# Cross-attention with low-rank weight updates, then a top-two mixture of experts

A Trainium2 kernel in raw Bass, and a series of changes to it. Each change is traced through the code, then its result is given.

The kernel runs in phases: prepare builds split weights and zeroes the slot buffer, attend computes attention per batch, project adds the residual and normalises, experts runs the gated feed-forward, and combine gathers and weights the results. Each phase gives every engine that it uses its own program, and counting semaphores order them; loops on the engines compute the awaited counts from the trip number. In experts, Pool scatters token rows into the DRAM buffer `slots` by `pos`, and each expert then takes whole steps of 256 rows. Expert weights pass through the two-slot stage `raw` into two halves of W1 and W2, refilled by Pool while PE uses the other half. Step results go through the two-slot buffer `y` to DRAM, and combine adds two gathered rows per token to x2.

## The inputs

The reference program's inputs, by name, type and shape:

~~~text
x: float32 [8, 224, 512]
ctx_768: float32 [8, 750, 384]
L0_xattn_Wq: float32 [512, 1024]
L0_xattn_Wk: float32 [384, 1024]
L0_xattn_Wv: float32 [384, 1024]
L0_xattn_Wo: float32 [1024, 512]
L0_xattn_bo: float32 [512]
L0_xattn_q_down: float32 [512, 32]
L0_xattn_q_up: float32 [32, 1024]
L0_xattn_q_alpha: float32 [1]
L0_xattn_k_down: float32 [384, 32]
L0_xattn_k_up: float32 [32, 1024]
L0_xattn_k_alpha: float32 [1]
L0_xattn_v_down: float32 [384, 32]
L0_xattn_v_up: float32 [32, 1024]
L0_xattn_v_alpha: float32 [1]
L0_xattn_o_down: float32 [1024, 32]
L0_xattn_o_up: float32 [32, 512]
L0_xattn_o_alpha: float32 [1]
L0_xattn_Wk_ipa: float32 [384, 1024]
L0_xattn_Wv_ipa: float32 [384, 1024]
L0_ffn_w_gate: float32 [512, 8]
L0_ffn_c_fc: float32 [8, 512, 1536]
L0_ffn_c_proj: float32 [8, 768, 512]
~~~

## The kernel

This version passes the check below. Parts that the changes do not touch are left out, as marked.

~~~python
from contextlib import ExitStack
import numpy as np
import concourse.bass as bass
from concourse import mybir
F32 = mybir.dt.float32
F32R = mybir.dt.float32r
I32 = mybir.dt.int32
U32 = mybir.dt.uint32
ALU = mybir.AluOpType
ACT = mybir.ActivationFunctionType
AX = mybir.AxisListType
B, N, D = 8, 224, 512
CTX, CD = 750, 384
IPA = 4
HEADS, DH = 16, 64
ID = HEADS * DH
RANK = 32
SCALE = DH ** -0.5
EPS = 1e-5
P = 128
QT, TQ = 2, 112
NT = B * QT
PAIRS = HEADS // 2
XC, CC = D // P, CD // P
KH, KHP = CTX // 2, CTX // 2 + 1
ORG = KH - 2
KC, KCN = 125, 6
VG, VH = 4, 4
E, F = 8, 768
FC = F // P
GROUPS = 8 + 3 * PAIRS + KCN * VG
SUB = 128
STEP = 2 * SUB
TOKENS = B * N
MAXSTEPS = (2 * TOKENS + E * (STEP - 1)) // STEP
KMAX = -(-TOKENS // STEP)
ROOM = MAXSTEPS + KMAX + 1
def prepare(nc, dram, const):
    wq_h, wq_l, wk_h, wk_l, wv_h, wv_l, ident, kipa, rstd, mean = (
        const[k] for k in ("wq_h", "wq_l", "wk_h", "wk_l", "wv_h", "wv_l", "ident", "kipa", "rstd", "mean"))
    with ExitStack() as ctx:
        def sb(name, shape, dt=F32):
            return ctx.enter_context(nc.sbuf_tensor(name, shape, dt))
        def sem(name):
            return ctx.enter_context(nc.semaphore(name))
# ... lines 46 to 65 left out
        ps_down = ctx.enter_context(nc.psum_tensor("ps_down", [RANK, 12, P], F32))
        ps_w = ctx.enter_context(nc.psum_tensor("ps_w", [P, 2, 512], F32))
        ps_i = ctx.enter_context(nc.psum_tensor("ps_i", [P, 512], F32))
        ps_v = ctx.enter_context(nc.psum_tensor("ps_v", [B * IPA, 2, 512], F32))
# ... lines 70 to 99 left out
        def _(sp):
            for i, (k, c0, n) in enumerate((("q", 0, XC), ("k", XC, CC), ("v", XC + CC, CC))):
                sp.dma_start(down[:, c0:c0 + n, :], dram[f"{k}_down"].rearrange("(c p) r -> p c r", p=P)).then_inc(small_loaded, 16)
                sp.dma_start(up[:, i, :], dram[f"{k}_up"]).then_inc(small_loaded, 16)
                sp.dma_start(alpha[:, i:i + 1], dram[f"{k}_alpha"].rearrange("(a o) -> a o", o=1).to_broadcast((P, 1))).then_inc(small_loaded, 16)
            for k in "kqv":
                sp.dma_start(raw[k][:], dram[f"W{k}"].rearrange("(c p) n -> p c n", p=P)).then_inc(w_loaded[k], 16)
            for b in range(B):
                sp.dma_start(ictx[b * IPA:(b + 1) * IPA, :], dram["ctx"][b, CTX - IPA:CTX, :]).then_inc(ipa_loaded, 16)
            sp.dma_start(wki[:], dram["Wk_ipa"].rearrange("(c p) n -> p c n", p=P)).then_inc(ipa_loaded, 16)
            sp.dma_start(wvi[:], dram["Wv_ipa"].rearrange("(c p) n -> p c n", p=P)).then_inc(ipa_loaded, 16)
            sp.wait_ge(consts_done, 1)
            rows = dram["slots"].rearrange("(s p) d -> p s d", p=P)
            half = ROOM * STEP // P // 2
            sp.dma_start(rows[:, 0:half], zero[:].rearrange("p (o d) -> p o d", o=1).to_broadcast((P, half, D))).then_inc(zeroed, 16)
            sp.dma_start(rows[:, half:2 * half], zero[:].rearrange("p (o d) -> p o d", o=1).to_broadcast((P, half, D))).then_inc(zeroed, 16)
            sp.wait_ge(prep_done, 3)
            sp.dma_start(dram["vipa"], vipa[:].rearrange("p h d -> p (h d)")).then_inc(vipa_stored, 16)
            sp.wait_ge(vipa_stored, 16)
            sp.wait_ge(zeroed, 32)
        @block.gpsimd
        def _(pool):
            nc.gpsimd.memset(ones[:], 1.0).then_inc(ident_done, 1)
            nc.gpsimd.memset(zero[:], 0.0).then_inc(consts_done, 1)
            pool.wait_ge(ident_done, 1)
            nc.gpsimd.affine_select(out=ident[:], in_=ones[:], compare_op=ALU.is_equal, fill=0.0, base=0,
                                    pattern=[[-1, P]], channel_multiplier=1).then_inc(ident_done, 1)
        @block.scalar
        def _(act):
            with act.Fori(0, B // 2) as two:
                b = two * 2
                for i in range(2):
                    act.wait_ge(bn_done, b * QT)
                    act.dma_start(xb[:, i], dram["x_pq"][bass.ds(b + i, 1)].rearrange("o p t d -> (o p) t d")).then_inc(x_loaded[i], 16)
            act.wait_ge(down_turned, 1)
            nc.scalar.copy(downT[:], ps_down[:, 0:XC + 2 * CC, :]).then_inc(down_copied, 1)
            for i, (k, c, n, _, s, _) in enumerate(pieces):
                act.wait_ge(eff_done, i + 1)
                nc.scalar.activation(split[k][0][:, c, n * 512:n * 512 + 512], raw[k][:, c, n * 512:n * 512 + 512],
                                     ACT.Copy, scale=s).then_inc(high_done, 1)
            act.wait_ge(kipa_done, 1)
            nc.scalar.copy(kipa[:, :, 0, :], ps_i[:, 0:PAIRS * B * IPA].rearrange("p (s j) -> p s j", s=PAIRS)).then_inc(kipa_h, 1)
            act.wait_ge(vipa_done, 1)
            nc.scalar.copy(vipa_h[:], ps_v[:].rearrange("p n (h d) -> p (n h) d", d=DH)).then_inc(vipa_hd, 1)
            act.wait_ge(aggr_done, NT + 1)
            nc.scalar.activation(std[:], mv[:, :, 1], ACT.Sqrt, bias=eps[:, 0:1]).then_inc(std_done, 1)
        @block.vector
        def _(dve):
            nc.vector.memset(eps[:], EPS).then_inc(aggr_done, 1)
            with dve.Fori(0, B // 2) as two:
                b = two * 2
                for i in range(2):
                    dve.wait_ge(x_loaded[i], b * 8 + 16)
                    for q in range(QT):
                        nc.vector.bn_stats(bn[:, bass.ds(b * QT + (i * QT + q), 1), :].rearrange("p o s -> p (o s)"), xb[:, i, q, :]).then_inc(bn_done, 1)
            dve.wait_ge(bn_done, NT)
            for n in range(NT):
                nc.vector.bn_aggr(mv[:, n, :], bn[:, n, :]).then_inc(aggr_done, 1)
            dve.wait_ge(small_loaded, 9 * 16)
            nc.vector.tensor_scalar(alpha_r[:], alpha[:], 1.0 / RANK, None, ALU.mult).then_inc(stats_done, 1)
            dve.wait_ge(stats_done, 1)
            for i, (k, c, n, _, s, j) in enumerate(pieces):
# ... lines 162 to 185 left out
        def _(pe):
            pe.wait_ge(ident_done, 2)
            pe.wait_ge(small_loaded, 9 * 16)
            for c in range(XC + 2 * CC):
                mm = nc.tensor.transpose(ps_down[:, c, :], down[:, c, :], ident[:])
            mm.then_inc(down_turned, 1)
            pe.wait_ge(down_copied, 1)
            for i, (k, c, n, dc, _, j) in enumerate(pieces):
                if i >= 2:
                    pe.wait_ge(eff_done, i - 1)
                nc.tensor.matmul(ps_w[:, i % 2, :], downT[:, dc, :], up[:, j, n * 512:n * 512 + 512],
                                 start=True, stop=True).then_inc(lora_done, 1)
            pe.wait_ge(ipa_loaded, (B + 2) * 16)
            for c in range(CC):
                mm = nc.tensor.transpose(ps_i[:, c * B * IPA:(c + 1) * B * IPA], ictx[:, c * P:(c + 1) * P], ident[0:B * IPA, 0:B * IPA])
            mm.then_inc(ictx_turned, 1)
            pe.wait_ge(ictx_copied, 1)
            for s in range(PAIRS):
                for c in range(CC):
                    mm = nc.tensor.matmul(ps_i[:, s * B * IPA:(s + 1) * B * IPA], wki[:, c, s * P:(s + 1) * P], ictxT[:, c, :],
                                          start=(c == 0), stop=(c == CC - 1))
            mm.then_inc(kipa_done, 1)
            for n in range(2):
                for c in range(CC):
                    mm = nc.tensor.matmul(ps_v[:, n, :], ictxT[:, c, :], wvi[:, c, n * 512:n * 512 + 512],
                                          start=(c == 0), stop=(c == CC - 1))
            mm.then_inc(vipa_done, 1)
# ... lines 213 to 231 left out
def attend(nc, dram, const):
    wq_h, wq_l, wk_h, wk_l, wv_h, wv_l, ident, kipa, rstd, mean = (
        const[k] for k in ("wq_h", "wq_l", "wk_h", "wk_l", "wv_h", "wv_l", "ident", "kipa", "rstd", "mean"))
    with ExitStack() as ctx:
        def sb(name, shape, dt=F32):
            return ctx.enter_context(nc.sbuf_tensor(name, shape, dt))
        def psum(name, shape):
            return ctx.enter_context(nc.psum_tensor(name, shape, F32))
        def sem(name):
            return ctx.enter_context(nc.semaphore(name))
# ... lines 242 to 246 left out
        K = sb("K", [P, 2, 2, 2, KHP], F32R)
        Q = sb("Q", [P, 2, 2, 2, N], F32R)
        V = sb("V", [KC, 2, KCN, VH, 2 * DH], F32R)
# ... lines 250 to 286 left out
        def group_no(b, n, ahead):
            return b * GROUPS + (n + GROUPS * ahead)
        def each_batch(engine, first, body):
            first()
            with engine.Fori(0, B - 1) as b:
                body(b, False)
            body(B - 1, True)
        @block.sync
        def _(sp):
            def load_ctx(b):
                src = dram["ctx"][b] if isinstance(b, int) else dram["ctx"][bass.ds(b, 1)].rearrange("o k d -> (o k) d")
                for h in range(2):
                    t0 = h * ORG
# ... lines 300 to 304 left out
            def load_x(b):
                src = dram["x_pq"][b] if isinstance(b, int) else dram["x_pq"][bass.ds(b, 1)].rearrange("o p t d -> (o p) t d")
                sp.dma_start(x_raw[:], src).then_inc(x_loaded, 16)
            def load_vipa(b, g):
                src = dram["vipa"].rearrange("(b h j) n -> b j h n", h=2, j=2)
                src = src[b] if isinstance(b, int) else src[bass.ds(b, 1)].rearrange("o j h n -> (o j) h n")
                sp.dma_start(vipa[:], src[:, :, g * VH * 2 * DH:(g + 1) * VH * 2 * DH]).then_inc(vipa_loaded, 16)
            def store(b, s):
                sp.wait_ge(out_done, b * HEADS + (2 * s + 2))
                dst = dram["oT"][s * P:(s + 1) * P]
                dst = dst[:, b, :] if isinstance(b, int) else dst[:, bass.ds(b, 1), :].rearrange("p o n -> p (o n)")
                sp.dma_start(dst, oT[:, s % 2, :]).then_inc(out_stored[s % 2], 16)
            def first():
                load_ctx(0)
                load_x(0)
                load_vipa(0, 0)
            def body(b, last):
                for s in range(PAIRS):
                    if s in (0, 2, 4):
                        g = s // 2 + 1
                        sp.wait_ge(vipa_used, b * VG + g)
                        load_vipa(b, g)
                    if s == 1 and not last:
                        sp.wait_ge(group_ready, group_no(b, 6, 0))
                        load_ctx(b + 1)
                        sp.wait_ge(x_normed, b + 1)
                        load_x(b + 1)
                    if s == 6 and not last:
                        sp.wait_ge(vipa_used, b * VG + VG)
                        load_vipa(b + 1, 0)
                    store(b, s)
            each_batch(sp, first, body)
            for i in range(2):
                sp.wait_ge(out_stored[i], 16 * B * PAIRS // 2)
        @block.gpsimd
        def _(pool):
            nc.gpsimd.memset(Q[:].bitcast(F32), 0.0).then_inc(cleared, 1)
            nc.gpsimd.memset(one[:], 1.0).then_inc(cleared, 1)
            for p in range(2):
                nc.gpsimd.memset(ctxT[p][:, :, :, KH:KHP].bitcast(F32), 0.0).then_inc(cleared, 1)
            def kipa_columns(b, n, s, ahead):
                pool.wait_ge(group_ready, group_no(b, n + 1, ahead))
                j0 = b * IPA + ahead * IPA
                src = kipa[:, s, :, bass.ds(j0, IPA)] if not isinstance(j0, int) else kipa[:, s, :, j0:j0 + IPA]
                nc.gpsimd.tensor_copy(K[:, s % 2, :, :, 0:2],
                                      src.bitcast(F32).rearrange("p l (h j) -> p l h j", h=2)).then_inc(kipa_ready, 1)
            def vipa_rows(b, n, g, ahead):
                pool.wait_ge(group_done, group_no(b, n + 1, ahead))
                pool.wait_ge(vipa_loaded, 16 * (b * VG + (g + ahead * VG + 1)))
                nc.gpsimd.tensor_tensor(V[0:2, g % 2, 0:4:3].rearrange("p c h d -> p c (h d)"), vipa[:],
                                        one[:].rearrange("p (o u) -> p o u", o=1).to_broadcast((2, 2, VH * 2 * DH)), ALU.mult).then_inc(vipa_used, 1)
            def normalise(b, k):
                pool.wait_ge(rsum_ready, b * HEADS + (k + 1))
                for q in range(QT):
                    p = prob[:, k % 2, q]
                    nc.gpsimd.tensor_tensor(p[:, :, 0:2], p[:, :, 0:2], rsum[:, k % 2, q, 1:2].rearrange("p (o u) -> p o u", o=1).to_broadcast((TQ, 2, 2)), ALU.mult)
                    last = nc.gpsimd.tensor_scalar(p[:, :, 2:KH], p[:, :, 2:KH], rsum[:, k % 2, q, 0:1], 1.0, ALU.mult, ALU.mult)
                last.then_inc(prob_ready, 1)
            def groups(b, todo, ahead):
                for n, what in todo:
                    if what[0] == "k" and what[2] == 0:
                        kipa_columns(b, n, what[1], ahead)
                    if what[0] == "v" and what[2] == KCN - 1:
                        vipa_rows(b, n, what[1], ahead)
            def first():
                pool.wait_ge(cleared, 4)
                groups(0, prologue, 0)
                normalise(0, 0)
            def body(b, last):
                for k in range(HEADS):
                    groups(b, per_head[k], 0)
                    if not last:
                        groups(b, after.get(k, []), 1)
                    if k + 1 < HEADS:
                        normalise(b, k + 1)
                    elif not last:
                        normalise(b + 1, 0)
            each_batch(pool, first, body)
# ... lines 383 to 385 left out
        def _(act):
# ... lines 387 to 415 left out
            def turned_part(b, k, j):
                act.wait_ge(turned, b * HEADS * 3 + (k * 3 + j + 1))
                nc.scalar.copy(pT[0][:, 2 * j:2 * j + 2, :].rearrange("p c n -> p (c n)"), ps_t[0:KC, (k * 3 + j) % 2, 0:2 * N]).then_inc(turned_high, 1)
            def first():
                act.wait_ge(cleared, 4)
                high(0, prologue, 0)
                exponentials(0, 0, 0)
                exponentials(0, 0, 1)
# ... lines 424 to 445 left out
        def _(dve):
# ... lines 447 to 485 left out
            def out_part(b, k):
                s = k // 2
                if k % 2 == 0:
                    dve.wait_ge(out_stored[s % 2], b * (16 * PAIRS // 2) + 16 * (s // 2))
                dve.wait_ge(out_low, b * HEADS + (k + 1))
                nc.vector.tensor_tensor(oT[k % 2 * DH:(k % 2 + 1) * DH, s % 2, :], ps_o[0:DH, 0:N], low_o[:, k % 2, :], ALU.add).then_inc(out_done, 1)
            def turned_part(b, k, j):
                dve.wait_ge(turned_high, b * HEADS * 3 + (k * 3 + j + 1))
                nc.vector.tensor_tensor(pT[1][:, 2 * j:2 * j + 2, :].rearrange("p c n -> p (c n)"), ps_t[0:KC, (k * 3 + j) % 2, 0:2 * N],
                                        pT[0][:, 2 * j:2 * j + 2, :].rearrange("p c n -> p (c n)").bitcast(F32), ALU.subtract).then_inc(turned_done, 1)
            def first():
                norm_x(0)
                dve.wait_ge(cleared, 4)
# ... lines 499 to 528 left out
        def _(pe):
            passes = ((0, 0), (1, 0), (0, 1))
            def project(b, todo, ahead):
                for n, what in todo:
# ... lines 533 to 562 left out
                    mm.then_inc(group_ready, 1)
            def score(b, k, q, first=False):
                s = k // 2
                if k % 2 == 0 and q == 0:
                    n = 11 if s == 0 else next(n for n, w in per_head[2 * s - 2] if w[0] == "q") + 1
                    pe.wait_ge(group_done, group_no(b, n, 0))
                    pe.wait_ge(kipa_ready, b * PAIRS + (s + 1))
                if not first:
                    pe.wait_ge(exp_done, scores_unit(b, k, q) - 1)
# ... lines 572 to 587 left out
            def values(b, k):
# ... lines 589 to 594 left out
                mm.then_inc(out_ready, 1)
            def first():
                pe.wait_ge(cleared, 4)
                project(0, prologue, 0)
                score(0, 0, 0, True)
                score(0, 0, 1, True)
# ... lines 601 to 621 left out
def project(nc, dram, const):
    ident, logits = const["ident"], const["logits"]
    OC = ID // P
    with ExitStack() as ctx:
        def sb(name, shape, dt=F32):
            return ctx.enter_context(nc.sbuf_tensor(name, shape, dt))
        def psum(name, shape):
            return ctx.enter_context(nc.psum_tensor(name, shape, F32))
        def sem(name):
            return ctx.enter_context(nc.semaphore(name))
# ... lines 632 to 685 left out
        def _(sp):
            sp.dma_start(down[:], dram["o_down"].rearrange("(c p) r -> p c r", p=P)).then_inc(small_loaded, 16)
            sp.dma_start(up[:], dram["o_up"]).then_inc(small_loaded, 16)
            sp.dma_start(alpha[:, 0:1], dram["o_alpha"].rearrange("(a o) -> a o", o=1).to_broadcast((P, 1))).then_inc(small_loaded, 16)
            sp.dma_start(wo[:], dram["Wo"].rearrange("(c p) n -> p c n", p=P)).then_inc(wo_loaded, 16)
            sp.dma_start(bo[:], dram["bo"].rearrange("(o d) -> o d", o=1).to_broadcast((TQ, D))).then_inc(small_loaded, 16)
            sp.dma_start(wg[:], dram["w_gate"].rearrange("(c p) e -> p c e", p=P)).then_inc(small_loaded, 16)
            def load(b, i):
                sp.dma_start(o_raw[:, i], dram["oT"].rearrange("(c p) b n -> p c b n", p=P)[:, :, bass.ds(b, 1), :].rearrange("p c o n -> p c (o n)")).then_inc(in_loaded[i], 16)
                sp.dma_start(x_in[:, i], dram["x_pq"][bass.ds(b, 1)].rearrange("o p t d -> (o p) t d")).then_inc(in_loaded[i], 16)
            load(0, 0)
            load(1, 1)
            with sp.Fori(0, B // 2 - 1) as two:
                for i in range(2):
                    sp.wait_ge(x2_done, two * 4 + QT * (i + 1))
                    load(two * 2 + (2 + i), i)
        @block.gpsimd
        def _(pool):
            pool.wait_ge(small_loaded, 5 * 16)
            with pool.Fori(0, B // 2) as two:
                for i in range(2):
                    pool.wait_ge(in_loaded[i], two * 32 + 32)
                    for q in range(QT):
                        nc.gpsimd.tensor_tensor(x_in[:, i, q], x_in[:, i, q], bo[:], ALU.add).then_inc(x2_partial, 1)
        @block.scalar
        def _(act):
            act.wait_ge(down_turned, 1)
            nc.scalar.copy(downT[:, 0:4], ps_w[0:RANK, 0].rearrange("r (c p) -> r c p", p=P))
            nc.scalar.copy(downT[:, 4:8], ps_w[0:RANK, 1].rearrange("r (c p) -> r c p", p=P)).then_inc(down_copied, 1)
            for c in range(OC):
                act.wait_ge(eff_done, c + 1)
                nc.scalar.copy(wo_h[:, c], wo[:, c]).then_inc(high_done, 1)
            def turned_copy(two, i):
                for q in range(QT):
                    T = two * 4 + (2 * i + q)
                    act.wait_ge(xn_turned, T + 1)
                    nc.scalar.copy(xnT[:, q], ps_t[:, q, 0:XC * TQ].rearrange("p (c t) -> p c t", c=XC)).then_inc(xn_copied, 1)
            def batch(two, i):
                act.wait_ge(in_loaded[i], two * 32 + 32)
                act.wait_ge(projected, two * 4 + 2 * i)
                for q in range(QT):
                    nc.scalar.copy(o_h[:, q], o_raw[:, i, :, q * TQ:(q + 1) * TQ]).then_inc(o_high, 1)
                for q in range(QT):
                    T = two * 4 + (2 * i + q)
                    act.wait_ge(var_done, T + 1)
                    nc.scalar.activation(std[:, q:q + 1], mv[:, q, 1:2], ACT.Sqrt, bias=eps[:, 0:1]).then_inc(std_done, 1)
                turned_copy(two, i)
                act.wait_ge(x2_done, two * 4 + QT * (i + 1))
                act.dma_start(dram["x2"][bass.ds(two * 2 + i, 1)].rearrange("o p t d -> (o p) t d"), x2[:, i]).then_inc(x2_stored[i], 16)
                act.wait_ge(xn_done, two * 4 + QT * (i + 1))
                act.dma_start(dram["xn2"][bass.ds(two * 2 + i, 1)].rearrange("o p t d -> (o p) t d"), xn[:, i]).then_inc(xn_stored[i], 16)
            with act.Fori(0, B // 2) as two:
                for i in range(2):
                    batch(two, i)
            for i in range(2):
                act.wait_ge(x2_stored[i], 16 * B // 2)
                act.wait_ge(xn_stored[i], 16 * B // 2)
        @block.vector
        def _(dve):
            nc.vector.memset(eps[:], EPS).then_inc(eps_set, 1)
            dve.wait_ge(small_loaded, 5 * 16)
            nc.vector.tensor_scalar(alpha[:, 1:2], alpha[:, 0:1], 1.0 / RANK, None, ALU.mult).then_inc(eps_set, 1)
            dve.wait_ge(eps_set, 2)
            dve.wait_ge(wo_loaded, 16)
            for c in range(OC):
                dve.wait_ge(lora_done, c + 1)
                nc.vector.scalar_tensor_tensor(out=wo[:, c], in0=ps_w[:, c % 2, :], scalar=alpha[:, 1:2], in1=wo[:, c],
                                               op0=ALU.mult, op1=ALU.add).then_inc(eff_done, 1)
                dve.wait_ge(high_done, c + 1)
                nc.vector.tensor_tensor(wo_l[:, c], wo[:, c], wo_h[:, c].bitcast(F32), ALU.subtract).then_inc(low_done, 1)
            with dve.Fori(0, B // 2) as two:
                for i in range(2):
                    for q in range(QT):
                        T = two * 4 + (2 * i + q)
                        dve.wait_ge(o_high, T + 1)
                        nc.vector.tensor_tensor(o_l[:, q], o_raw[:, i, :, q * TQ:(q + 1) * TQ], o_h[:, q].bitcast(F32), ALU.subtract).then_inc(o_split, 1)
                    dve.wait_ge(x2_stored[i], two * 16)
                    for q in range(QT):
                        T = two * 4 + (2 * i + q)
                        dve.wait_ge(projected, T + 1)
                        dve.wait_ge(x2_partial, T + 1)
                        nc.vector.tensor_tensor(x2[:, i, q], ps_o[:, q, :], x_in[:, i, q], ALU.add).then_inc(x2_done, 1)
                        dve.wait_ge(x2_done, T + 1)
                        nc.vector.bn_stats(bn[:, q], x2[:, i, q]).then_inc(stats, 1)
                        dve.wait_ge(stats, T + 1)
                        dve.sem_inc(passed, 1)
                        nc.vector.bn_aggr(mv[:, q], bn[:, q]).then_inc(var_done, 1)
                        dve.wait_ge(std_done, T + 1)
                        nc.vector.reciprocal(rstd[:, q:q + 1], std[:, q:q + 1]).then_inc(rstd_done, 1)
                        dve.wait_ge(rstd_done, T + 1)
                        dve.wait_ge(xn_stored[i], two * 16)
                        nc.vector.tensor_scalar(xn[:, i, q], x2[:, i, q], mv[:, q, 0:1], rstd[:, q:q + 1], ALU.subtract, ALU.mult).then_inc(xn_done, 1)
                    for q in range(QT):
                        T = two * 4 + (2 * i + q)
                        dve.wait_ge(gated, T + 1)
                        nc.vector.tensor_copy(logits[:, bass.ds(T, 1), :].rearrange("p o e -> p (o e)"), ps_l[:, q, 0:E]).then_inc(logits_done, 1)
        @block.tensor
        def _(pe):
            pe.wait_ge(small_loaded, 5 * 16)
            for c in range(OC):
                mm = nc.tensor.transpose(ps_w[0:RANK, c // 4, c % 4 * P:(c % 4 + 1) * P], down[:, c], ident[:])
            mm.then_inc(down_turned, 1)
            pe.wait_ge(down_copied, 1)
            for c in range(OC):
                if c >= 2:
                    pe.wait_ge(eff_done, c - 1)
                nc.tensor.matmul(ps_w[:, c % 2, :], downT[:, c], up[:], start=True, stop=True).then_inc(lora_done, 1)
            pe.wait_ge(low_done, OC)
            with pe.Fori(0, B // 2) as two:
                for i in range(2):
                    for q in range(QT):
                        T = two * 4 + (2 * i + q)
                        pe.wait_ge(o_split, T + 1)
                        for n, (c, (a, m)) in enumerate((c, p) for c in range(OC) for p in ((0, 0), (1, 0), (0, 1))):
                            mm = nc.tensor.matmul(ps_o[:, q, :], (o_h, o_l)[a][:, q, c], (wo_h, wo_l)[m][:, c], start=(n == 0), stop=(n == 3 * OC - 1))
                        mm.then_inc(projected, 1)
                    for q in range(QT):
                        T = two * 4 + (2 * i + q)
                        pe.wait_ge(xn_done, T + 1)
                        for c in range(XC):
                            mm = nc.tensor.transpose(ps_t[:, q, c * TQ:(c + 1) * TQ], xn[:, i, q, c * P:(c + 1) * P], ident[0:TQ, 0:TQ])
                        mm.then_inc(xn_turned, 1)
                    for q in range(QT):
                        T = two * 4 + (2 * i + q)
                        pe.wait_ge(xn_copied, T + 1)
                        for c in range(XC):
                            mm = nc.tensor.matmul(ps_l[:, q, 0:E], xnT[:, q, c], wg[:, c], start=(c == 0), stop=(c == XC - 1))
                        mm.then_inc(gated, 1)
def experts(nc, dram, const):
    ident, logits, pos, weight = (const[k] for k in ("ident", "logits", "pos", "weight"))
    with ExitStack() as ctx:
        def sb(name, shape, dt=F32):
            return ctx.enter_context(nc.sbuf_tensor(name, shape, dt))
        def psum(name, shape):
            return ctx.enter_context(nc.psum_tensor(name, shape, F32))
        def sem(name):
            return ctx.enter_context(nc.semaphore(name))
# ... lines 823 to 831 left out
        RING = 2 * 2 * FC * SUB // D
# ... lines 833 to 887 left out
        PIECES = XC + FC * D // (2 * F)
        def piece_src(e, c):
            w1 = dram["c_fc"].rearrange("e (c p) f -> e c p f", p=P)
            w2 = dram["c_proj"].rearrange("e (h c p) d -> e h p c d", p=P, h=2)
            if c < XC:
                return w1[e, c] if isinstance(e, int) else w1[bass.ds(e, 1), c].rearrange("o p f -> (o p) f")
            return w2[e, c - XC] if isinstance(e, int) else w2[bass.ds(e, 1), c - XC].rearrange("o p c d -> (o p) c d")
        def stage(i, c):
            return raw[:, i] if c < XC else raw[:, i].rearrange("p (c d) -> p c d", d=D)
        def piece_dst(buf, part, c):
            if c < XC:
                return W1[:, buf, part, c]
            h = (c - XC) * (FC // 2)
            return W2[:, buf, part, h:h + FC // 2].rearrange("p c d -> p (c d)")
        def each_step(engine, body):
            engine.wait_ge(table_ready, 1)
            with engine.Fori(0, E // 2) as pair:
                for buf in range(2):
                    e = pair * 2 + buf
                    n = engine.value_load(table[0:1, bass.ds(e, 1)], min_val=1, max_val=KMAX)
                    first = engine.value_load(table[0:1, bass.ds(e + E, 1)], min_val=0, max_val=MAXSTEPS - 1)
                    with engine.Fori(0, n) as j:
                        body(buf, first + j, e)
        @block.sync
        def _(sp):
            for c in range(PIECES):
                if c >= 2:
                    sp.wait_ge(w0_ready, c - 1)
                sp.dma_start(stage(c % 2, c), piece_src(0, c)).then_inc(raw_loaded[c % 2], 16)
            for n in range(NT):
                if n >= RING:
                    sp.wait_ge(scattered[n % RING], 32 * (n // RING))
                sp.dma_start(rows[:, n % RING], dram["xn2"][n // QT, :, n % QT]).then_inc(rows_loaded[n % RING], 16)
            for i in range(RING):
                sp.wait_ge(scattered[i], 32 * len(range(i, NT, RING)))
            slots = dram["slots"].rearrange("(g s p) d -> g p s d", s=2, p=P)
            ys = dram["slots"].rearrange("(g s p) d -> g s p d", s=2, p=P)
            def load(g):
                sp.dma_start(xg[:], slots[bass.ds(g, 1)].rearrange("o p s d -> (o p) s d")).then_inc(x_loaded, 16)
            load(0)
            sp.wait_ge(turned, 2)
            load(1)
            def body(buf, g, e):
                sp.wait_ge(y_done, g * 2 + 1)
                sp.dma_start(ys[bass.ds(g, 1), 0].rearrange("o p d -> (o p) d"), y[:, 0]).then_inc(y_stored[0], 16)
                sp.wait_ge(turned, g * 6 + 6)
                load(g + 2)
                sp.wait_ge(y_done, g * 2 + 2)
                sp.dma_start(ys[bass.ds(g, 1), 1].rearrange("o p d -> (o p) d"), y[:, 1]).then_inc(y_stored[1], 16)
            each_step(sp, body)
            steps = sp.value_load(table[0:1, 2 * E - 1:2 * E], min_val=0, max_val=MAXSTEPS - 1) \
                + sp.value_load(table[0:1, E - 1:E], min_val=1, max_val=KMAX)
            sp.wait_ge(x_loaded, steps * 16 + 32)
            for i in range(2):
                sp.wait_ge(y_stored[i], steps * 16)
            sp.sem_inc(ended, 1)
        @block.gpsimd
        def _(pool):
            nc.gpsimd.memset(ones[:], 1.0).then_inc(const_set, 1)
            pool.wait_ge(const_set, 1)
            nc.gpsimd.affine_select(out=tri[:], in_=ones[:], compare_op=ALU.is_gt, fill=0.0, base=0,
                                    pattern=[[1, TQ]], channel_multiplier=-1).then_inc(tri_set, 1)
            pool.wait_ge(table_ready, 1)
            for n in range(NT):
                pool.wait_ge(rows_loaded[n % RING], 16 * (n // RING + 1))
                for j in range(2):
                    nc.gpsimd.indirect_dma_start(out=dram["slots"], out_offset=bass.IndirectOffsetOnAxis(ap=pos[:, j, n:n + 1], axis=0),
                                                 in_=rows[:, n % RING], in_offset=None).then_inc(scattered[n % RING], 16)
            def weights(e, buf):
                for c in range(PIECES):
                    if c < 2:
                        pool.dma_start(stage(c, c), piece_src(e, c)).then_inc(stage_loaded[c], 16)
                for c in range(PIECES):
                    pool.wait_ge(stage_loaded[c % 2], (e - 1) * (8 * PIECES) + 16 * (c // 2 + 1))
                    pool.sem_inc(passed, 1)
                    nc.gpsimd.tensor_scalar(piece_dst(buf, 0, c), raw[:, c % 2], 1.0, 1.0, ALU.mult, ALU.mult).then_inc(w_high, 1)
                    pool.wait_ge(w_high, (e - 1) * PIECES + (c + 1))
                    nc.gpsimd.tensor_tensor(piece_dst(buf, 1, c), raw[:, c % 2], piece_dst(buf, 0, c).bitcast(F32), ALU.subtract).then_inc(w_ready, 1)
                    if c + 2 < PIECES:
                        pool.wait_ge(w_ready, (e - 1) * PIECES + (c + 1))
                        pool.sem_inc(passed, 1)
                        pool.dma_start(stage(c % 2, c + 2), piece_src(e, c + 2)).then_inc(stage_loaded[c % 2], 16)
            pool.wait_ge(w0_ready, PIECES)
            weights(1, 1)
            with pool.Fori(0, E // 2 - 1) as pair:
                for buf in range(2):
                    e = pair * 2 + (buf + 2)
                    steps = pool.value_load(table[0:1, bass.ds(e + (E - 1), 1)], min_val=1, max_val=MAXSTEPS - 1)
                    pool.wait_ge(y_ready, steps * 2)
                    pool.sem_inc(passed, 1)
                    pool.wait_ge(w_ready, (e - 1) * PIECES)
                    pool.sem_inc(passed, 1)
                    weights(e, buf)
        @block.scalar
        def _(act):
            act.wait_ge(shifted_ready, 1)
            nc.scalar.activation(expo[:], shifted[:], ACT.Exp)
            nc.scalar.activation(second_e[:], second[:], ACT.Exp).then_inc(expo_ready, 1)
            for c in range(PIECES):
                act.wait_ge(raw_loaded[c % 2], 16 * (c // 2 + 1))
                nc.scalar.copy(piece_dst(0, 0, c), raw[:, c % 2]).then_inc(w0_high, 1)
            def high(no, dst, src):
                act.wait_ge(turned, no + 1)
                nc.scalar.copy(dst, src.rearrange("p (c t) -> p c t", t=SUB)).then_inc(turned_high, 1)
            def silu(g, s):
                act.wait_ge(hidden, g * 2 + (s + 1))
                nc.scalar.activation(act_sb[:, s], ps_h[s][:].rearrange("p j n -> p (j n)")[:, 0:F], ACT.Silu).then_inc(silu_done, 1)
            def out(g, s):
                act.wait_ge(y_ready, g * 2 + (s + 1))
                act.wait_ge(y_stored[s], g * 16)
                nc.scalar.copy(y[:, s], ps_y[:]).then_inc(y_done, 1)
            for s in range(2):
                high(s, xT[:, s, 0], ps_t[:])
            def body(buf, g, e):
                no = g * 6 + 2
                silu(g, 0)
                high(no, hT[:, 0, 0, 0:3], ps_t[:, 0:3 * SUB])
                high(no + 1, hT[:, 0, 0, 3:6], ps_t[:, 0:3 * SUB])
                silu(g, 1)
                high(no + 2, xT[:, 0, 0], ps_t[:])
                out(g, 0)
                high(no + 3, xT[:, 1, 0], ps_t[:])
                high(no + 4, hT[:, 1, 0, 0:3], ps_h[0][:, 0, 0:3 * SUB])
                high(no + 5, hT[:, 1, 0, 3:6], ps_h[0][:, 1, 0:3 * SUB])
                out(g, 1)
            each_step(act, body)
        @block.vector
        def _(dve):
# ... lines 1016 to 1075 left out
            for s in range(2):
                low(s, xT[:, s, 1], xT[:, s, 0], ps_t[:])
            def body(buf, g, e):
                no = g * 6 + 2
                glu(g, 0)
# ... lines 1081 to 1089 left out
        def _(pe):
# ... lines 1091 to 1096 left out
            def turn(dst, src):
# ... lines 1098 to 1100 left out
                mm.then_inc(turned, 1)
            def hidden_bank(buf, s, j):
                for n, (c, (a, m)) in enumerate((c, p) for c in range(XC) for p in passes):
                    mm = nc.tensor.matmul(ps_h[s][:, j], xT[:, s, a, c], W1[:, buf, m, c, j * 512:(j + 1) * 512], start=(n == 0), stop=(n == 3 * XC - 1))
                return mm
            def result(buf, s):
                for n, (c, (a, m)) in enumerate((c, p) for c in range(FC) for p in passes):
                    mm = nc.tensor.matmul(ps_y[:], hT[:, s, a, c], W2[:, buf, m, c], start=(n == 0), stop=(n == 3 * FC - 1))
                mm.then_inc(y_ready, 1)
            pe.wait_ge(table_ready, 1)
            pe.wait_ge(x_loaded, 16)
# ... lines 1112 to 1114 left out
            pe.wait_ge(turned_done, 2)
            pe.wait_ge(w0_ready, PIECES)
            def body(buf, g, e):
                no = g * 6 + 2
                pe.wait_ge(w_ready, e * PIECES)
                for j in range(3):
                    mm = hidden_bank(buf, 0, j)
# ... lines 1122 to 1127 left out
                turn(ps_t[:], act_sb[:, 0, F // 2:F])
                hidden_bank(buf, 1, 2).then_inc(hidden, 1)
                pe.wait_ge(x_loaded, g * 16 + 32)
                pe.wait_ge(turned_done, no + 2)
                turn(ps_t[:], xg[:, 0])
                pe.wait_ge(y_done, g * 2)
                result(buf, 0)
                pe.wait_ge(turned_done, no + 3)
# ... lines 1136 to 1139 left out
                pe.wait_ge(turned_done, no + 6)
                pe.wait_ge(y_done, g * 2 + 1)
                result(buf, 1)
            each_step(pe, body)
def combine(nc, dram, const):
    pos, weight = const["pos"], const["weight"]
    RING = 4
    with ExitStack() as ctx:
        def sb(name, shape, dt=F32):
            return ctx.enter_context(nc.sbuf_tensor(name, shape, dt))
        def sem(name):
            return ctx.enter_context(nc.semaphore(name))
        x2 = sb("x2_in", [TQ, NT, D])
        got = sb("got", [TQ, RING, 2, D])
        part = sb("part", [TQ, RING, D])
        x2_loaded = sem("x2_loaded")
        gathered = [sem(f"gathered{i}") for i in range(RING)]
        first_added = sem("first_added")
        added = sem("added")
# ... lines 1159 to 1161 left out
        def _(sp):
            sp.dma_start(x2[:].rearrange("p (b t) d -> p b t d", t=QT), dram["x2"].rearrange("b p t d -> p b t d")).then_inc(x2_loaded, 16)
            for n in range(NT):
                sp.wait_ge(added, n + 1)
                sp.dma_start(dram["out_pq"][n // QT, :, n % QT], x2[:, n]).then_inc(stored, 16)
            sp.wait_ge(stored, 16 * NT)
        @block.gpsimd
        def _(pool):
            for n in range(NT):
                if n >= RING:
                    pool.wait_ge(added, n - RING + 1)
                for j in range(2):
                    nc.gpsimd.indirect_dma_start(out=got[:, n % RING, j], out_offset=None, in_=dram["slots"],
                                                 in_offset=bass.IndirectOffsetOnAxis(ap=pos[:, j, n:n + 1], axis=0)).then_inc(gathered[n % RING], 16)
        @block.vector
        def _(dve):
            dve.wait_ge(x2_loaded, 16)
            for n in range(NT):
                dve.wait_ge(gathered[n % RING], 32 * (n // RING + 1))
                nc.vector.scalar_tensor_tensor(out=part[:, n % RING], in0=got[:, n % RING, 0], scalar=weight[:, 0, n:n + 1], in1=x2[:, n],
                                               op0=ALU.mult, op1=ALU.add).then_inc(first_added, 1)
                dve.wait_ge(first_added, n + 1)
                nc.vector.scalar_tensor_tensor(out=x2[:, n], in0=got[:, n % RING, 1], scalar=weight[:, 1, n:n + 1], in1=part[:, n % RING],
                                               op0=ALU.mult, op1=ALU.add).then_inc(added, 1)
def block_kernel(nc, x, ctx_768, Wq, Wk, Wv, Wo, bo, q_down, q_up, q_alpha, k_down, k_up, k_alpha, v_down, v_up,
                 v_alpha, o_down, o_up, o_alpha, Wk_ipa, Wv_ipa, w_gate, c_fc, c_proj, out):
    dram = dict(x=x, ctx=ctx_768, Wq=Wq, Wk=Wk, Wv=Wv, Wo=Wo, bo=bo, q_down=q_down, q_up=q_up, q_alpha=q_alpha,
                k_down=k_down, k_up=k_up, k_alpha=k_alpha, v_down=v_down, v_up=v_up, v_alpha=v_alpha,
                o_down=o_down, o_up=o_up, o_alpha=o_alpha, Wk_ipa=Wk_ipa, Wv_ipa=Wv_ipa,
                w_gate=w_gate, c_fc=c_fc, c_proj=c_proj,
                x_pq=x.rearrange("b (t p) d -> b p t d", p=TQ), out_pq=out.rearrange("b (t p) d -> b p t d", p=TQ))
    for name, shape in (("vipa", [B * IPA, HEADS * 2 * DH]), ("oT", [ID, B, N]), ("x2", [B, TQ, QT, D]), ("xn2", [B, TQ, QT, D]),
                        ("slots", [ROOM * STEP, D])):
        dram[name] = nc.dram_tensor(f"{name}_scratch", shape, F32).ap()
    with ExitStack() as ctx:
        const = {}
        def sb(stack, name, shape, dt=F32):
            const[name] = stack.enter_context(nc.sbuf_tensor(name, shape, dt))
        sb(ctx, "ident", [P, P])
        sb(ctx, "logits", [TQ, NT, E])
        sb(ctx, "pos", [TQ, 2, NT], U32)
        sb(ctx, "weight", [TQ, 2, NT])
        with ExitStack() as inner:
            sb(inner, "kipa", [P, PAIRS, 2, B * IPA], F32R)
            sb(inner, "rstd", [TQ, NT])
            sb(inner, "mean", [TQ, NT])
# ... lines 1208 to 1215 left out
_INS = ["x", "ctx_768"] + [f"L0_xattn_{n}" for n in (
    "Wq", "Wk", "Wv", "Wo", "bo", "q_down", "q_up", "q_alpha", "k_down", "k_up", "k_alpha", "v_down", "v_up", "v_alpha",
    "o_down", "o_up", "o_alpha", "Wk_ipa", "Wv_ipa")] + [f"L0_ffn_{n}" for n in ("w_gate", "c_fc", "c_proj")]
def kernel(**inputs):
# ... lines 1220 to 1223 left out
    for name in _INS:
        a = np.ascontiguousarray(inputs[name])
        arrays[f"in_{name}"] = a
        args.append(nc.dram_tensor(f"in_{name}", a.shape, mybir.dt.from_np(a.dtype), kind="ExternalInput").ap())
    args.append(nc.dram_tensor("out_0", (B, N, D), F32, kind="ExternalOutput").ap())
# ... lines 1229 to 1232 left out
~~~

## The check

Each version is built for the chip and then run in the instruction-level simulator with its race detector on. The run must end, and the outputs must be finite and agree with the reference within bounds. A version can fail by a data race (a PSUM bank conflict among them), a semaphore race, a deadlock, NaN or inf, wrong values, a read of memory that it has not written, or a refusal by the build. The simulator fills memory that was never written with NaN and refuses most reads of bytes that still belong to an earlier tile.

## Change 1, to the kernel above

~~~diff
--- before.py
+++ after.py
@@ -109,8 +109,8 @@
             sp.dma_start(wki[:], dram["Wk_ipa"].rearrange("(c p) n -> p c n", p=P)).then_inc(ipa_loaded, 16)
             sp.dma_start(wvi[:], dram["Wv_ipa"].rearrange("(c p) n -> p c n", p=P)).then_inc(ipa_loaded, 16)
             sp.wait_ge(consts_done, 1)
-            rows = dram["slots"].rearrange("(s p) d -> p s d", p=P)
-            half = ROOM * STEP // P // 2
+            rows = dram["slots"][0:(MAXSTEPS + 2) * STEP].rearrange("(s p) d -> p s d", p=P)
+            half = rows.shape[1] // 2
             sp.dma_start(rows[:, 0:half], zero[:].rearrange("p (o d) -> p o d", o=1).to_broadcast((P, half, D))).then_inc(zeroed, 16)
             sp.dma_start(rows[:, half:2 * half], zero[:].rearrange("p (o d) -> p o d", o=1).to_broadcast((P, half, D))).then_inc(zeroed, 16)
             sp.wait_ge(prep_done, 3)
@@ -921,7 +921,7 @@
             for i in range(RING):
                 sp.wait_ge(scattered[i], 32 * len(range(i, NT, RING)))
             slots = dram["slots"].rearrange("(g s p) d -> g p s d", s=2, p=P)
-            ys = dram["slots"].rearrange("(g s p) d -> g s p d", s=2, p=P)
+            ys = dram["ys"].rearrange("(g s p) d -> g s p d", s=2, p=P)
             def load(g):
                 sp.dma_start(xg[:], slots[bass.ds(g, 1)].rearrange("o p s d -> (o p) s d")).then_inc(x_loaded, 16)
             load(0)
@@ -940,7 +940,6 @@
             sp.wait_ge(x_loaded, steps * 16 + 32)
             for i in range(2):
                 sp.wait_ge(y_stored[i], steps * 16)
-            sp.sem_inc(ended, 1)
         @block.gpsimd
         def _(pool):
             nc.gpsimd.memset(ones[:], 1.0).then_inc(const_set, 1)
@@ -1171,7 +1170,7 @@
                 if n >= RING:
                     pool.wait_ge(added, n - RING + 1)
                 for j in range(2):
-                    nc.gpsimd.indirect_dma_start(out=got[:, n % RING, j], out_offset=None, in_=dram["slots"],
+                    nc.gpsimd.indirect_dma_start(out=got[:, n % RING, j], out_offset=None, in_=dram["ys"],
                                                  in_offset=bass.IndirectOffsetOnAxis(ap=pos[:, j, n:n + 1], axis=0)).then_inc(gathered[n % RING], 16)
         @block.vector
         def _(dve):
@@ -1191,7 +1190,7 @@
                 w_gate=w_gate, c_fc=c_fc, c_proj=c_proj,
                 x_pq=x.rearrange("b (t p) d -> b p t d", p=TQ), out_pq=out.rearrange("b (t p) d -> b p t d", p=TQ))
     for name, shape in (("vipa", [B * IPA, HEADS * 2 * DH]), ("oT", [ID, B, N]), ("x2", [B, TQ, QT, D]), ("xn2", [B, TQ, QT, D]),
-                        ("slots", [ROOM * STEP, D])):
+                        ("slots", [ROOM * STEP, D]), ("ys", [ROOM * STEP, D])):
         dram[name] = nc.dram_tensor(f"{name}_scratch", shape, F32).ap()
     with ExitStack() as ctx:
         const = {}
~~~

The change gives the expert outputs their own DRAM buffer ys, from which combine gathers, zeroes only the first (MAXSTEPS + 2) * STEP rows of slots, and drops the closing increment of ended. Two things are to be checked: whether every slots row that load reads has been zeroed or scattered beforehand, and whether every ys row that combine gathers has been stored and has landed by then.

`MAXSTEPS` is 5624 // 256 = 21, so the zeroed part is 23 * 256 = 5888 rows, 46 blocks of 128; `half` is 23 and the two DMAs cover all 46. `load` takes groups of 256 rows: 0, 1, then `g + 2` per step. 3584 assignments over eight experts, each rounded up to whole steps, make at most 21 steps, so the last group loaded is at most 22, the last one zeroed. In prepare, sp waits `zeroed` to 32; the scatters need `rows_loaded` from later DMAs of sp, and sp waits every `scattered` total before `load(0)`. Each row read has been written.

Per step sp stores both 128-row halves of group g to `ys`, and combine gathers with the same `pos` that placed the tokens. Each `y_stored[i]` gains 16 per step, and sp still waits for the full `steps * 16` on both before its experts program ends. The removed `sp.sem_inc(ended, 1)` stood behind those waits and held no store, and no printed line waits for `ended`. The change of phase to combine is untouched, so the gathers find landed rows.

Verdict: it passes the check.

Result: the version passed the check.

## Change 2, on top of change 1

~~~diff
--- before.py
+++ after.py
@@ -940,6 +940,7 @@
             sp.wait_ge(x_loaded, steps * 16 + 32)
             for i in range(2):
                 sp.wait_ge(y_stored[i], steps * 16)
+            sp.sem_inc(ended, 1)
         @block.gpsimd
         def _(pool):
             nc.gpsimd.memset(ones[:], 1.0).then_inc(const_set, 1)
@@ -952,7 +953,7 @@
                 for j in range(2):
                     nc.gpsimd.indirect_dma_start(out=dram["slots"], out_offset=bass.IndirectOffsetOnAxis(ap=pos[:, j, n:n + 1], axis=0),
                                                  in_=rows[:, n % RING], in_offset=None).then_inc(scattered[n % RING], 16)
-            def weights(e, buf):
+            def weights(e, buf, first):
                 for c in range(PIECES):
                     if c < 2:
                         pool.dma_start(stage(c, c), piece_src(e, c)).then_inc(stage_loaded[c], 16)
@@ -966,17 +967,17 @@
                         pool.wait_ge(w_ready, (e - 1) * PIECES + (c + 1))
                         pool.sem_inc(passed, 1)
                         pool.dma_start(stage(c % 2, c + 2), piece_src(e, c + 2)).then_inc(stage_loaded[c % 2], 16)
+            def free(e):
+                steps = pool.value_load(table[0:1, bass.ds(e + E, 1)], min_val=0, max_val=MAXSTEPS - 1)
+                pool.wait_ge(y_ready, steps * 2)
+                pool.sem_inc(passed, 1)
             pool.wait_ge(w0_ready, PIECES)
-            weights(1, 1)
             with pool.Fori(0, E // 2 - 1) as pair:
                 for buf in range(2):
-                    e = pair * 2 + (buf + 2)
-                    steps = pool.value_load(table[0:1, bass.ds(e + (E - 1), 1)], min_val=1, max_val=MAXSTEPS - 1)
-                    pool.wait_ge(y_ready, steps * 2)
-                    pool.sem_inc(passed, 1)
-                    pool.wait_ge(w_ready, (e - 1) * PIECES)
-                    pool.sem_inc(passed, 1)
-                    weights(e, buf)
+                    free(pair * 2 + buf)
+                    weights(pair * 2 + (buf + 1), 1 - buf, False)
+            free(E - 2)
+            weights(E - 1, 1, False)
         @block.scalar
         def _(act):
             act.wait_ge(shifted_ready, 1)
~~~

The change folds weights(1, 1) into the Pool loop, replaces the y_ready and w_ready waits before each weights call by free, adds an unused parameter, and restores the increment of ended. Two things are to be checked: whether free holds each call until the W1 and W2 half it overwrites is no longer read, and whether raw has been fully read before the next call's first two DMAs write it.

`free(e)` reads `table[0:1, bass.ds(e + E, 1)]`, the first step of expert e, and waits for `y_ready` at twice that. Each call of `weights` is preceded by `free` for the expert one lower, so all steps up to two experts back, the last users of that half, have given both results. MATMULs complete in program order, so their reads of W1 and W2 are over. Expert 1's call waits for 0, and half 1 has no earlier reader. The half is free.

In `weights`, `PIECES` is 6 and the `w_ready` wait stands under `if c + 2 < PIECES:`, so it covers subtractions c = 0 to 3. The subtraction of c = 5 reads `raw[:, 1]`, and no later wait in that call counts it. Before expert 2, `free(1)` counts only expert 0's results, which need none of expert 1's pieces. Then `pool.dma_start(stage(c, c), piece_src(e, c))` with c = 1 writes `raw[:, 1]`. The Trainium skill, "GPSIMD Engine Reference", states that completion does not hold back the next Pool instruction, and no wait here orders the new weights behind the subtraction.

Verdict: it fails with a data race.

Result: the version failed with a data race.

~~~text
RaceCondition: Single-core race (core 0)
WRITE(w_stage) without proper synchronization with prior op READ(w_stage) which is Pool instruction #689, but this WRITE is only synchronized with Pool instructions through #688. The current op is SDMA packets on SWDGE queue 0 (qPoolDynamic) engines 0,1,2,3,4,5,6,7,8,9,10,11,12,13,14,15 (#39 on engine 0).
Prior Instruction I-6998 :  PL TensorTensor wait:S[w_high]>=R[Pool_tmp_6995] out=[dt.float32r@w2_set+10752:[[12288, 128], [1, 1536]]] in=[dt.float32@w_stage_set+1536:[[3072, 128], [1, 1536]], dt.float32@w2_set+7680:[[12288, 128], [1, 1536]]] op=AluOpType.subtract  update:S[w_ready]++1
[cut]
~~~

## Change 3, to the kernel above

~~~diff
--- before.py
+++ after.py
@@ -924,11 +924,13 @@
             ys = dram["slots"].rearrange("(g s p) d -> g s p d", s=2, p=P)
             def load(g):
                 sp.dma_start(xg[:], slots[bass.ds(g, 1)].rearrange("o p s d -> (o p) s d")).then_inc(x_loaded, 16)
+            for i in range(2):
+                sp.sem_inc(y_stored[i], 16)
             load(0)
             sp.wait_ge(turned, 2)
             load(1)
             def body(buf, g, e):
-                sp.wait_ge(y_done, g * 2 + 1)
+                sp.wait_ge(y_done, g * 2 + 2)
                 sp.dma_start(ys[bass.ds(g, 1), 0].rearrange("o p d -> (o p) d"), y[:, 0]).then_inc(y_stored[0], 16)
                 sp.wait_ge(turned, g * 6 + 6)
                 load(g + 2)
~~~

The change adds 16 to each y_stored semaphore before the first load and has sp wait for y_done to reach g * 2 + 2 before storing y[:, 0]. Two things are to be checked: whether that y_done count can be reached without the load and stores queued behind it, and whether the y_stored waits in out and at sp's end imply that the stores they guard have landed.

`y_done` reaches `g * 2 + 2` with `out(g, 1)`, which needs `result(buf, 1)`. PE's printed `x_loaded` wait in that step is `g * 16 + 32`, loads 0 to g + 1, all issued by sp before that step, and `act.wait_ge(y_stored[s], g * 16)` asks only for stores of earlier steps. Nothing queued behind the raised wait is needed, so it is passed.

`y_stored[1]` stands at 16 before any store, and step 0's store of `y[:, 1]` lifts it to 32. `out(1, 0)` is covered by another path: PE first waits for `load(2)`, queued behind the store of `y[:, 0]` on the same 16 engines, and the Trainium skill, "DMA: Bandwidth & Descriptors", says an earlier descriptor has then finished reading. The store of `y[:, 1]` is issued after `load(2)`.

`out(1, 1)` waits for 16, which the added increment alone supplies, and `nc.scalar.copy(y[:, s], ps_y[:])` overwrites `y[:, 1]` under that store. sp's closing `steps * 16` is one store short too, a second fault met only after the last step.

Verdict: it fails with a data race.

Result: the version failed with a data race.

~~~text
RaceCondition: Single-core race (core 0)
WRITE(y) without proper synchronization with prior op READ(y) that updates y1_stored to 32, but this WRITE only waited on y1_stored >= 16. The prior op is SDMA packets on HWDGE queue of SP (qSPDynamicHW) engines 0,1,2,3,4,5,6,7,8,9,10,11,12,13,14,15 (#225 on engine 0).
Prior Instruction I-6660 :  SP DMACopy out=[dt.float32@slots_scratch_set:R[SP_tmp_6658][[512, 128], [1, 512]], R64[SP_bcreg1_lo:SP_bcreg1_hi]] in=[dt.float32@y_set+512:[[1024, 128], [1, 512]], R64[SP_bcreg1_lo:SP_bcreg1_hi]] queue=qSPDynamicHW mode=Copy oob_is_err=True cce_op=AluOpType.bypass single_packet=False ant_dge_precooked=True  update:S[y1_stored]+=16
[cut]
~~~
